# A change to a kernel

A Trainium2 kernel in raw Bass. Each change is traced through the code before it is run; then its result is given, and at the end why.

## The inputs

From the reference program:

~~~python
kernel_name = 'mk_seq_postln_d2_jaxref_r8_2be78f'
~~~

The reference program's inputs, by name, type and shape:

~~~text
L0_attn_x: float32 [1, 1024, 512]
L0_attn_A_log: float32 [512, 16]
L0_attn_D: float32 [512]
L0_attn_x_proj_w: float32 [48, 512]
L0_attn_dt_proj_w: float32 [512, 16]
L0_attn_dt_proj_b: float32 [512]
L0_ffn_W_gate: float16 [1792, 512]
L0_ffn_W_up: float16 [1792, 512]
L0_ffn_W_down: float16 [512, 1792]
L1_attn_wq: float32 [512, 512]
L1_attn_wk: float32 [512, 512]
L1_attn_wv: float32 [512, 512]
L1_attn_wo: float32 [512, 512]
L1_ffn_gate_qweight: int32 [64, 1376]
L1_ffn_gate_scales: float16 [4, 1376]
L1_ffn_gate_zeros: int32 [4, 172]
L1_ffn_up_qweight: int32 [64, 1376]
L1_ffn_up_scales: float16 [4, 1376]
L1_ffn_up_zeros: int32 [4, 172]
L1_ffn_down_qweight: int32 [172, 512]
L1_ffn_down_scales: float16 [11, 512]
L1_ffn_down_zeros: int32 [11, 64]
~~~

## The kernel

This version passes the check below. Parts that the changes do not touch are left out, as marked.

~~~python
import concourse.bass as bass
from concourse import mybir
from contextlib import ExitStack
P = 128
T = 1024
TT = T // P
D = 512
DC = D // P
NS = 16
DTR = 16
F0 = 1792
M0 = F0 // P
F1 = 1376
M1 = (F1 + P - 1) // P
TAIL = F1 - (M1 - 1) * P
NH = 32
HD = D // NH
NP = NH // 2
GH = 4
NG = NH // GH
HALF = 512
EPS = 1e-5
WS = 256.0
PACK = 8
SERIES = 2.0 ** -7
DT_BANK = (4, 6, 4, 4)
TURN_BANK = (2, 4, 4, 4)
SUB = P // 2
LN_BANKS = ((4, 5, 6, 7), (0, 1), (0, 1), (0, 1))
LAG = 4
class Tally:
    def __init__(self, eng, sem):
        self.eng, self.sem, self.at = eng, sem, 0
    def done(self, ins):
        ins.then_inc(self.sem, 1)
        self.at = self.at + 1
        self.eng.wait_ge(self.sem, self.at)
    def loop(self, i, per):
        self.base = self.at
        self.at = self.base + i * per
    def end(self, passes, per):
        self.at = self.base + passes * per
def build(nc, x_fm, a_log, d_skip, xw, dtw, wg0, wu0, wd0, wq, wk, wv, wo,
          w1_q, w1_s, w1_z, ident, fold, mask, cos, sin, shifts, out):
    f32, f16, bf16, i32, u8 = mybir.dt.float32, mybir.dt.float16, mybir.dt.bfloat16, mybir.dt.int32, mybir.dt.uint8
    ALU = mybir.AluOpType
    ACT = mybir.ActivationFunctionType
    AX = mybir.AxisListType.X
    ds = bass.ds
    ctx = ExitStack()
    with ctx:
        arena = ctx.enter_context(nc.sbuf_tensor("arena", [P, 200 * 256], f32))
        def view(kb, cols, dt):
            size = 4 if dt in (f32, i32) else 2
            a = int(kb * 256)
            return arena[:, a:a + cols * size // 4].bitcast(dt) if dt != f32 else arena[:, a:a + cols]
        def small(name, shape, dt=f32):
            return ctx.enter_context(nc.sbuf_tensor(name, shape, dt))
        def sem(name):
            return ctx.enter_context(nc.semaphore(name))
        ps = ctx.enter_context(nc.psum_tensor("ps", [P, 8, HALF], f32))
        def banks(a, n):
            return ps[:, a:a + n, :].rearrange("p b n -> p (b n)")
        xT = view(0, DC * T, f32).rearrange("p (c t) -> p c t", c=DC)
        dt_ = view(16, 2 * T, f32).rearrange("p (c t) -> p c t", c=2)
        dtx = view(32, T, f32)
        dtx_tok = [view(kb, 2 * T, f16).rearrange("p (s q d) -> p s q d", s=2, q=TT) for kb in (36, 40)]
        diag = [view(kb, 2 * TT * SUB, f16).rearrange("p (s q t) -> p s q t", s=2, q=TT)
                for kb in (24, 26, 28, 30, 44, 46, 140, 142, 154, 172, 174, 176, 178, 180, 182, 184)]
        b_tok = view(156, 2 * TT * NS, f16).rearrange("p (s q n) -> p s q n", s=2, q=TT)
        ident64 = view(157, SUB, f16)
        b_rows = view(128, T, f32)
        c_all = view(48, NS * T, f32).rearrange("p (n t) -> p n t", n=NS)
        dA = view(112, 2 * T, f32).rearrange("p (b t) -> p b t", b=2)
        hst = view(120, 2 * T, f32).rearrange("p (b t) -> p b t", b=2)
        hC = [view(kb, T, f32) for kb in (128, 132, 186, 190)]
        sel = view(136, NS * P, bf16).rearrange("p (n m) -> p n m", n=NS)
        bc = view(144, T, bf16)
        rest = view(108, T, f32)
        mid = view(104, T, bf16)
        dt_in = view(146, T, f32)
        e_, log_e, small_e = view(150, T, f32), view(194, T, f32), view(198, T, f16)
        wg0_sb = view(158, DC * F0, f16).rearrange("p (c m) -> p c m", c=DC)
        wu0_sb = view(172, DC * F0, f16).rearrange("p (c m) -> p c m", c=DC)
        wd0_sb = view(186, M0 * D, f16).rearrange("p (m d) -> p m d", m=M0)
        xtok = view(16, TT * D, f32).rearrange("p (i d) -> p i d", i=TT)
# ... lines 87 to 90 left out
        sg = view(104, 2 * T, f32).rearrange("p (b t) -> p b t", b=2)
        h32 = view(112, 2 * T, f32).rearrange("p (b t) -> p b t", b=2)
        wraw = view(0, 2 * DC * D, f32).rearrange("p (b c d) -> p b c d", b=2, c=DC)
        wsp = view(120, 4 * 2 * DC * D, f16).rearrange("p (w s c d) -> p w s c d", w=4, s=2, c=DC)
        ident_sb = small("ident_sb", [P, P])
        fold_sb = small("fold_sb", [P, 2 * NS])
        alog_sb = small("alog_sb", [P, DC, NS])
        negA = small("negA", [P, DC, NS])
        dskip_sb = small("dskip_sb", [P, DC])
        series_sb = small("series_sb", [P, 1])
        square_sb = small("square_sb", [P, 1])
        xw_sb = small("xw_sb", [P, DC, 2 * NS + DTR])
        dtw_sb = small("dtw_sb", [2 * NS + DTR + 1, D])
# ... lines 104 to 115 left out
        def qkv_bank(t, w):
            return (4, 5, 2, 3)[(3 * t + w) % 4]
# ... lines 118 to 150 left out
        LEAD = 9
        BEFORE_TURN = 1
# ... lines 153 to 161 left out
        SEARCH = [(i, dst, slices) for i in range(TT) for dst, slices in max_units(i)]
        UNITS = len(SEARCH) + 1
        BODY = UNITS + 2
        SIDE_FIRST = 0.05
        OUT_AT = 8
# ... lines 167 to 177 left out
        EARLY_TILES = TT - 2
        EARLY = sum(len(max_units(i)) for i in range(EARLY_TILES))
        FIRST_HIGH = next(k for k, (i, _, slices) in enumerate(SEARCH) if slices[0][1] + slices[0][2] > HALF)
        def early_units(t, place):
            units = [k for k, (i, _, _) in enumerate(SEARCH) if i == t - 2]
            return units[2 * place:2 * place + 2]
        def turned_at(steps):
            return steps.index(("turn",))
        def ring_base(g):
            if isinstance(g, int) and g == 0:
                return UNITS + LEAD
            return 2 * UNITS + LEAD - BODY + g * BODY - (LEAD if isinstance(g, int) and g == NG - 1 else 0)
        def exp_units(j):
            return [(a,) for a in range(GH)] if T - P * j > HALF else [(0, 1), (2, 3)]
        EXPS = sum(len(exp_units(j)) for j in range(TT))
        def value_pieces(j):
            return ([(6, P * j, HALF, 0)] if j < 4 else []) + [(7, max(P * j - HALF, 0), HALF, max(HALF - P * j, 0))]
# ... lines 195 to 237 left out
        NB = 2 * DC + DC
# ... lines 239 to 256 left out
        gate1_done, up1_done, silu1_done, h1_done, h1h_done, h1l_done = (
            sem("gate1_done"), sem("up1_done"), sem("silu1_done"), sem("h1_done"), sem("h1h_done"), sem("h1l_done"))
        out_stored = [sem("out_stored0"), sem("out_stored1")]
        ld_xw, ld_small, ld_w0 = sem("ld_xw"), sem("ld_small"), sem("ld_w0")
        ld_x = [sem(f"ld_x{c}") for c in range(DC)]
        ld_wraw = [sem(f"ld_wraw{w}") for w in range(4)]
        sel_built, consts_made = sem("sel_built"), sem("consts_made")
        xp_done, bc_split, dtin_done, negA_done = sem("xp_done"), sem("bc_split"), sem("dtin_done"), sem("negA_done")
        dtl_done, z_abs, softlog, dt_done = sem("dtl_done"), sem("z_abs"), sem("softlog"), sem("dt_done")
        c_bcast, c_kept = sem("c_bcast"), sem("c_kept")
        b_kept, b_turned, b_high, diag_built, ident64_made = (
            sem("b_kept"), sem("b_turned"), sem("b_high"), sem("diag_built"), sem("ident64_made"))
        bc_taken = sem("bc_taken")
        z_pos, dtx_done, dtx_turned, tok_high_done, tok_low_done = (
            sem("z_pos"), sem("dtx_done"), sem("dtx_turned"), sem("tok_high_done"), sem("tok_low_done"))
        dA_done, dbx_done, scan_done, hc_done = sem("dA_done"), sem("dbx_done"), sem("scan_done"), sem("hc_done")
        y_added, y_taken = sem("y_added"), sem("y_taken")
        x_kept = sem("x_kept")
        ln_in, ln_taken, var_done, sdev_done, x_normed = sem("ln_in"), sem("ln_taken"), sem("var_done"), sem("sdev_done"), sem("x_normed")
# ... lines 276 to 282 left out
        def _(sp):
            sp.dma_start(xw_sb[:], xw.rearrange("(c p) r -> p c r", p=P)).then_inc(ld_xw, 16)
            for c in range(DC):
                sp.dma_start(xT[:, c, :], x_fm[c * P:(c + 1) * P, :]).then_inc(ld_x[c], 16)
            for dst, src in ((fold_sb[:], fold), (dtw_sb[2 * NS:, :], dtw), (dskip_sb[:], d_skip),
                             (alog_sb[:], a_log.rearrange("(c p) n -> p c n", p=P)), (ident_sb[:], ident)):
                sp.dma_start(dst, src).then_inc(ld_small, 16)
            sp.dma_start(wg0_sb[:], wg0.rearrange("(c p) m -> p c m", p=P)).then_inc(ld_w0, 16)
            sp.wait_ge(dbx_done, DC * NS)
            sp.dma_start(wu0_sb[:], wu0.rearrange("(c p) m -> p c m", p=P)).then_inc(ld_w0, 16)
            sp.wait_ge(y_added, DC * NS)
            sp.dma_start(wd0_sb[:], wd0.rearrange("(m p) d -> p m d", p=P)).then_inc(ld_w0, 16)
            sp.wait_ge(ln_in, TT)
            for w, src in enumerate((wq, wk, wv, wo)):
                if w >= 2:
# ... lines 298 to 302 left out
            def pad_keys(g, slot, half):
                at = slice(half * HALF, (half + 1) * HALF)
                for b in range(2):
                    sp.dma_start(k_pad[slot][64 * b:64 * b + 64, b::2, at],
                                 k_st[64 * b:64 * b + 64, ds(2 * g, 2), at]).then_inc(k_padded[slot][half], 16)
            def put_rows(g, use):
                sp.wait_ge(ring_read, use)
                for b in range(2):
                    for r in range(2):
                        sp.dma_start(q_st[64 * b + 48:64 * b + 49, ds(2 * g + r, 1), :],
                                     m_row[2 * r + b:2 * r + b + 1, :].unsqueeze(1)).then_inc(m_rows, 16)
            sp.wait_ge(pads_zeroed, 1)
            for i in range(TT):
# ... lines 316 to 340 left out
            def load_tile(m, slot):
                sp.dma_start(w_words[slot][:], w1_q[ds(m, 1)].rearrange("m r n -> (m r) n")).then_inc(ld_w1[slot], 16)
                sp.dma_start(w_scales[slot][:], w1_s[ds(m, 1), :].broadcast_to([P, NB * P])).then_inc(ld_w1[slot], 16)
                sp.dma_start(w_zeros[slot][:], w1_z[ds(m, 1), :].broadcast_to([P, NB * P // PACK])).then_inc(ld_w1[slot], 16)
            sp.wait_ge(v_ringed, NG)
            sp.wait_ge(pv_step, (NG - 1) * TT)
# ... lines 347 to 362 left out
        def _(pe):
            pe.wait_ge(ld_xw, 16)
            for c in range(DC):
                pe.wait_ge(ld_x[c], 16)
                for h in range(2):
                    last = nc.tensor.matmul(banks(6 + h, 1)[0:2 * NS + DTR, :], xw_sb[:, c, :],
                                            xT[:, c, h * HALF:(h + 1) * HALF], start=(c == 0), stop=(c == DC - 1))
            last.then_inc(xp_done, 1)
            def dt_linear(c):
                for h in range(2):
                    last = nc.tensor.matmul(banks(DT_BANK[c] + h, 1), dtw_sb[2 * NS:, c * P:(c + 1) * P],
                                            dt_in[2 * NS:2 * NS + DTR + 1, h * HALF:(h + 1) * HALF], start=True, stop=True)
                last.then_inc(dtl_done, 1)
            def bcast(n):
                for h in range(2):
                    last = nc.tensor.matmul(banks(4 + h, 1), sel[:, n, :], bc[:, h * HALF:(h + 1) * HALF],
                                            start=True, stop=True)
                last.then_inc(c_bcast, 1)
            def add_y(slot, start, stop):
                for h in range(2):
                    for r in range(2):
                        rows = slice(SUB * r, SUB * r + SUB)
                        last = nc.tensor.matmul(ps[SUB * h:SUB * h + SUB, 6 + r, :], ident_sb[rows, rows],
                                                hC[slot][rows, h * HALF:(h + 1) * HALF], start=start, stop=stop)
                last.then_inc(y_added, 1)
            def turn_rows():
                for q in range(TT):
                    last = nc.tensor.transpose(ps[:, 0, q * NS:(q + 1) * NS], b_rows[0:NS, q * P:(q + 1) * P], ident_sb[0:NS, 0:NS])
                last.then_inc(b_turned, 1)
            def turn_dtx(c):
                pe.wait_ge(dtx_done, c + 1)
                for q in range(TT):
                    last = nc.tensor.transpose(ps[:, TURN_BANK[c] + q // 4, (q % 4) * P:(q % 4 + 1) * P], dtx[:, q * P:(q + 1) * P], ident_sb[:])
                last.then_inc(dtx_turned, 1)
            def make_dbx(n, c):
                i = n + NS * c
                if i >= 2:
                    pe.wait_ge(scan_done, i - 1)
                if c == 0:
                    pe.wait_ge(diag_built, n + 1)
                if n == 0:
                    pe.wait_ge(tok_low_done, c + 1)
                for q in range(TT):
                    for k, (s, e) in enumerate(((0, 0), (0, 1), (1, 0))):
                        for r in range(2):
                            rows = slice(SUB * r, SUB * r + SUB)
                            last = nc.tensor.matmul(ps[:, 2 * (i % 2) + r, q * SUB:(q + 1) * SUB], dtx_tok[c % 2][rows, s, q, :],
                                                    diag[n][rows, e, q, :], start=(k == 0), stop=(k == 2))
                last.then_inc(dbx_done, 1)
            pe.wait_ge(dtin_done, 1)
            pe.wait_ge(ld_small, 5 * 16)
            dt_linear(0)
            pe.wait_ge(b_kept, 1)
            turn_rows()
            pe.wait_ge(bc_split, 1)
            dt_linear(1)
            pe.wait_ge(sel_built, 1)
            pe.wait_ge(z_pos, 1)
            bcast(0)
            turn_dtx(0)
            for c in range(DC):
                for n in range(NS):
                    i = n + NS * c
                    make_dbx(n, c)
                    if c == 0 and n + 1 < NS:
                        pe.wait_ge(c_kept, n + 1)
                        bcast(n + 1)
                    if 1 <= c < DC - 1 and n == 1:
                        dt_linear(c + 1)
                    if c + 1 < DC and n == (NS - 1 if c == 0 else 11):
                        if c == 0:
                            pe.wait_ge(c_kept, NS)
                        turn_dtx(c + 1)
                    if i >= LAG:
                        pe.wait_ge(hc_done, i - LAG + 1)
                        if n == LAG:
                            if c:
                                pe.wait_ge(y_taken, c)
                            else:
                                pe.wait_ge(z_pos, 2)
                        add_y(i % 4, n == LAG, n == LAG - 1)
            for n in range(NS - LAG, NS):
                pe.wait_ge(hc_done, (DC - 1) * NS + n + 1)
                add_y(n % 4, False, n == NS - 1)
            def norm_stage(ln, make, turn=True, straight=False, between=None):
                def produce(t, u, first):
                    if not first:
                        pe.wait_ge(ln_taken if ln else x_normed, TT * max(ln - 1, 0) + t + 1 - len(LN_BANKS[ln]))
                    make(t, LN_BANKS[ln][t % 4] if ln == 0 else u).then_inc(ln_in, 1)
                def turn_tile(t, u, first):
                    pe.wait_ge(x_normed, TT * ln + t + 1)
                    if not first:
                        pe.wait_ge(xl_done, TT * ln + t - 1)
                    for c in range(DC):
                        last = nc.tensor.transpose(ps[:, 2 + u, c * P:(c + 1) * P], xn[:, u, c * P:(c + 1) * P], ident_sb[:])
                    last.then_inc(x_turned, 1)
                produce(0, 0, True)
                produce(1, 1, True)
                for t in range(2, TT if straight else 4):
                    produce(t, t % 2, ln == 0 and t < 4)
                    if turn:
                        turn_tile(t - 2, t % 2, t < 4)
                if not straight:
                    with pe.Fori(2, TT // 2) as k:
                        for u in range(2):
                            produce(2 * k + u, u, False)
                            if turn:
                                turn_tile(2 * k + u - 2, u, False)
                if between is not None:
                    between()
                if turn:
                    turn_tile(TT - 2, 0, False)
                    turn_tile(TT - 1, 1, False)
            def turn_residual(t, u):
                for c in range(DC):
                    last = nc.tensor.transpose(ps[:, u, c * P:(c + 1) * P], xT[:, c, t * P:(t + 1) * P], ident_sb[:])
                return last
# ... lines 480 to 486 left out
            def first_projections():
                pe.wait_ge(xl_done, TT + 1)
                pe.wait_ge(w_low, 4)
                project(0, xh, xl, 0, qkv_bank(0, 0), q_proj)
                project(1, xh, xl, 0, qkv_bank(0, 1), k_proj)
# ... lines 492 to 505 left out
            def first_gate_up0():
                pe.wait_ge(ld_w0, 3 * 16)
                pe.wait_ge(xl_done, TT // 2)
                gate_up0(0, 0, (0,), first=True)
# ... lines 510 to 536 left out
            def ring_slot(use, n):
                need = use + n - (n > 0)
                if not isinstance(need, int) or need > 0:
                    pe.wait_ge(ring_read, need)
                return n % 2
# ... lines 542 to 673 left out
            def project_out(t, u):
                pe.wait_ge(ol_done, t + 1)
                return project(3, oh, ol, t, u, None)
# ... lines 677 to 688 left out
            def first_gate_up1():
                pe.wait_ge(w1_low, 1)
                pe.wait_ge(xl_done, 2 * TT + TT // 2)
                gate_up1(0, 0, (0,), first=True)
# ... lines 693 to 714 left out
        def _(act):
# ... lines 716 to 718 left out
            own.done(nc.scalar.activation(negA[:], alog_sb[:], ACT.Exp))
            nc.scalar.mul(negA[:], negA[:], -1.0).then_inc(negA_done, 1)
            act.wait_ge(negA_done, 1)
            act.wait_ge(xp_done, 1)
            act.wait_ge(consts_made, 4)
            nc.scalar.copy(dt_in[2 * NS:2 * NS + DTR, :], banks(6, 2)[2 * NS:2 * NS + DTR, :]).then_inc(dtin_done, 1)
            act.wait_ge(bc_taken, 1)
            nc.scalar.copy(b_rows[0:NS, :].rearrange("p (q r t) -> p r q t", q=TT, r=2),
                           banks(6, 2)[0:NS, :].rearrange("p (r q t) -> p r q t", q=TT, r=2)).then_inc(b_kept, 1)
            def soft_log(c, part):
                if part == 0:
                    act.wait_ge(dtl_done, c + 1)
                    if c:
                        act.wait_ge(dt_done, c)
                    nc.scalar.activation(e_[:], banks(DT_BANK[c], 2), ACT.Abs).then_inc(z_abs, 1)
                    act.wait_ge(z_abs, c + 1)
                    own.done(nc.scalar.activation(e_[:], e_[:], ACT.Exp, scale=-1.0))
                elif part == 1:
                    nc.scalar.activation(dt_[:, c % 2, :], e_[:], ACT.Square, bias=square_sb[:], scale=3.0 ** -0.5).then_inc(softlog, 1)
                    nc.scalar.activation(small_e[:], e_[:], ACT.Relu, bias=series_sb[:], scale=-1.0).then_inc(softlog, 1)
                elif part == 2:
                    nc.scalar.activation(log_e[:], e_[:], ACT.Ln, bias=1.0).then_inc(softlog, 1)
                else:
                    if c:
                        act.wait_ge(dtx_turned, c)
                    nc.scalar.activation(dtx[:], banks(DT_BANK[c], 2), ACT.Relu).then_inc(z_pos, 1)
            def tok_high(c):
                act.wait_ge(dtx_turned, c + 1)
                nc.scalar.copy(dtx_tok[c % 2][:, 0].rearrange("p q d -> p (q d)"), banks(TURN_BANK[c], 2)).then_inc(tok_high_done, 1)
            for part in range(4):
                soft_log(0, part)
            for c in range(DC):
                act.wait_ge(dt_done, c + 1)
                def step(n):
                    i = n + NS * c
                    if i >= 2:
                        act.wait_ge(scan_done, i - 1)
                    nc.scalar.activation(dA[:, i % 2, :], dt_[:, c % 2, :], ACT.Exp, scale=negA[:, c, n:n + 1]).then_inc(dA_done, 1)
                    if c == 0:
                        act.wait_ge(c_bcast, n + 1)
                        nc.scalar.copy(c_all[:, n, :], banks(4, 2)).then_inc(c_kept, 1)
                for n in range(NS):
                    step(n)
                    if c == 0 and n == 0:
                        tok_high(0)
                        soft_log(1, 3)
                    if c + 1 < DC and 2 <= n < (5 if c == 0 else 6):
                        soft_log(c + 1, (0, 1, 2)[n - 2] if c == 0 else (0, 3, 1, 2)[n - 2])
                    if c + 1 < DC and n == (NS - 1 if c == 0 else 11):
                        tok_high(c + 1)
            def norm_stage(ln, turn=True):
                def high(t, u):
                    act.wait_ge(x_turned, TT * ln + t + 1)
                    nc.scalar.copy(XH[ln][:, :, ds(t * P, P)], ps[:, 2 + u, :].rearrange("p (c t) -> p c t", c=DC)).then_inc(xh_done, 1)
                def root(t, u):
                    act.wait_ge(var_done, TT * ln + t + 1)
                    nc.scalar.activation(sdev[:, u:u + 1], vare[:, u:u + 1], ACT.Sqrt).then_inc(sdev_done, 1)
                root(0, 0)
                root(1, 1)
                with act.Fori(0, TT // 2 - 1) as k:
                    for u in range(2):
                        if turn:
                            high(2 * k + u, u)
                        root(2 * k + u + 2, u)
                if turn:
                    high(TT - 2, 0)
                    high(TT - 1, 1)
            XH = {0: xh, 1: xh}
            norm_stage(0)
            def weight_high(w):
                act.wait_ge(ld_wraw[w], 16)
                nc.scalar.mul(wsp[:, w, 0], wraw[:, w % 2], WS).then_inc(w_high, 1)
            def ffn0(m, u, first):
# ... lines 792 to 795 left out
                act.wait_ge(h_done, m + 1)
                nc.scalar.copy(hh[:, m, :], h32[:, u, :]).then_inc(hh_done, 1)
            for m in range(4):
                ffn0(m, m % 2, m < 2)
# ... lines 800 to 809 left out
            def keep_queries(t):
                act.wait_ge(q_turned, t + 1)
                nc.scalar.copy(q_st[:, :, ds(t * P, P)], banks(6, 2).bitcast(f16).rearrange("p (r t) -> p r t", r=NP)).then_inc(q_kept, 1)
# ... lines 813 to 828 left out
            def keep_out(g, use):
                act.wait_ge(pv_step, TT * (g + 1))
                act.wait_ge(ring_read, use)
                nc.scalar.copy(o_raw[:], banks(6, 2)).then_inc(o_kept, 1)
# ... lines 833 to 854 left out
            def high_out(t):
                act.wait_ge(o_turned, t + 1)
                nc.scalar.copy(oh[:, :, t * P:(t + 1) * P], ps[:, 4 + t % 4, :].rearrange("p (c t) -> p c t", c=DC)).then_inc(oh_done, 1)
            for t in range(TT):
                high_out(t)
# ... lines 860 to 868 left out
            def ffn1(m, u, first):
                act.wait_ge(gate1_done, m + 1)
                if not first:
                    act.wait_ge(h1_done, m - 1)
                nc.scalar.activation(sg1[:, u, :], banks(4 - 4 * u, 2), ACT.Silu, scale=1.0 / WS).then_inc(silu1_done, 1)
                act.wait_ge(h1_done, m + 1)
                nc.scalar.copy(h1h[:, m, :], h132[:, u, :]).then_inc(h1h_done, 1)
            weights_high(1, 1, True)
            ffn1(0, 0, True)
# ... lines 878 to 882 left out
                    ffn1(2 * k + u, u, False)
            ffn1(M1 - 1, 0, False)
            norm_stage(3, turn=False)
        @block.gpsimd
        def _(pool):
            for c in range(DC):
                def step(n, u, first):
                    i = n + NS * c
                    pool.wait_ge(scan_done, i + 1)
                    if c == 0:
                        pool.wait_ge(c_kept, n + 1)
                    if not first:
                        pool.wait_ge(y_added, i - 3)
                    nc.gpsimd.tensor_tensor(hC[u][:], hst[:, u % 2, :], c_all[:, n, :], ALU.mult).then_inc(hc_done, 1)
                for n in range(4):
                    step(n, n, c == 0)
                with pool.Fori(1, NS // 4) as k:
                    for u in range(4):
                        step(4 * k + u, u, False)
            def keep(ln):
                with pool.Fori(0, TT // 2) as k:
                    for u in range(2):
                        pool.wait_ge(x_normed, TT * ln + 2 * k + u + 1)
                        nc.gpsimd.tensor_copy(xtok[:, 2 * k + u, :], xn[:, u, :]).then_inc(x_kept, 1)
            keep(0)
            pool.wait_ge(w_low, 4)
            nc.gpsimd.memset(tok_stack[:], 0.0).then_inc(stacks_set, 1)
            pool.wait_ge(stacks_set, 1)
            nc.gpsimd.memset(tok_stack[:, 1, :, 48:49], 1.0).then_inc(stacks_set, 1)
            pool.wait_ge(hl_done, M0)
            pool.wait_ge(up_done, M0)
            for slot in range(2):
                nc.gpsimd.memset(v_ring[slot][:], 1.0).then_inc(v_ones, 1)
            nc.gpsimd.memset(view(112, GH * T // 2, f32), 0.0).then_inc(pads_zeroed, 1)
            keep(1)
            def stack(t):
                for w in range(2):
                    pool.wait_ge(roped, 2 * t + w + 1)
                    nc.gpsimd.tensor_tensor(rot_a[:, w], rot_a[:, w], rot_b[:, w], ALU.add).then_inc(rope_summed, 1)
                for w in range(2):
                    pool.wait_ge(stack_high, 2 * t + w + 1)
                    at = 16 if w == 0 else 32
                    nc.gpsimd.tensor_tensor(tok_stack[:, w, :, at:at + HD], rot_a[:, w], tok_stack[:, w, :, 0:HD],
                                            ALU.subtract).then_inc(stack_low, 1)
            with pool.Fori(0, TT) as t:
                stack(t)
            pool.wait_ge(v_proj, TT)
            nc.gpsimd.memset(view(120, GH * T // 2, f32), 0.0).then_inc(pads_zeroed, 1)
            pool.wait_ge(v_kept, TT)
            pool.wait_ge(v_ones, 2)
            def ring_values(g, slot, first=False):
                if not first:
                    pool.wait_ge(pv_step, TT * (g - 1))
                nc.gpsimd.tensor_copy(v_ring[slot][:, :, :, 0:HD],
                                      v_tok[:, :, ds(g * GH * HD, GH * HD)].rearrange("p i (a d) -> p i a d", a=GH)).then_inc(v_ringed, 1)
# ... lines 938 to 942 left out
            for m in range(2):
                pool.wait_ge(w1_full, m + 1)
                nc.gpsimd.tensor_tensor(w_full[:], w_full[:], w_scales[m][:], ALU.mult).then_inc(w1_scaled, 1)
            keep(2)
            with pool.Fori(1, M1 // 2) as k:
                for u in range(2):
                    pool.wait_ge(w1_full, 2 * k + u + 1)
                    nc.gpsimd.tensor_tensor(w_full[:], w_full[:], w_scales[u][:], ALU.mult).then_inc(w1_scaled, 1)
            pool.wait_ge(w1_full, M1)
            nc.gpsimd.tensor_tensor(w_full[:], w_full[:], w_scales[0][:], ALU.mult).then_inc(w1_scaled, 1)
        @block.vector
        def _(dve):
            own = Tally(dve, dve_own)
            dve.wait_ge(ld_small, 5 * 16)
            nc.vector.tensor_copy(sel[:], fold_sb[:, NS:].unsqueeze(2).broadcast_to([P, NS, P])).then_inc(sel_built, 1)
            nc.vector.tensor_tensor(ident64[:], ident_sb[:, 0:SUB], ident_sb[:, SUB:P], ALU.add).then_inc(ident64_made, 1)
            nc.vector.tensor_scalar(dskip_sb[:], dskip_sb[:], 1.0, None, ALU.add).then_inc(consts_made, 1)
            nc.vector.memset(square_sb[:], -(3.0 ** 0.5) / 4).then_inc(consts_made, 1)
            nc.vector.memset(series_sb[:], SERIES).then_inc(consts_made, 1)
            nc.vector.memset(dt_in[2 * NS:4 * NS, :], 1.0).then_inc(consts_made, 1)
            own.done(nc.vector.memset(bc[:], 0.0))
            dve.wait_ge(xp_done, 1)
            R = 2 * NS
            own.done(nc.vector.tensor_copy(bc[0:R, :], banks(6, 2)[0:R, :]))
            nc.vector.tensor_tensor(rest[0:R, :], banks(6, 2)[0:R, :], bc[0:R, :], ALU.subtract).then_inc(bc_taken, 1)
            dve.wait_ge(bc_taken, 1)
            own.done(nc.vector.tensor_copy(mid[0:R, :], rest[0:R, :]))
            own.done(nc.vector.tensor_copy(bc[R:2 * R, :], mid[0:R, :]))
            nc.vector.tensor_tensor(bc[2 * R:3 * R, :], rest[0:R, :], mid[0:R, :], ALU.subtract).then_inc(bc_split, 1)
            dve.wait_ge(b_turned, 1)
            b_src = ps[:, 0, 0:TT * NS].rearrange("p (q n) -> p q n", q=TT)
            nc.vector.tensor_copy(b_tok[:, 0], b_src).then_inc(b_high, 1)
            dve.wait_ge(b_high, 1)
            nc.vector.tensor_tensor(b_tok[:, 1], b_src, b_tok[:, 0], ALU.subtract).then_inc(b_high, 1)
            dve.wait_ge(b_high, 2)
            dve.wait_ge(ident64_made, 1)
            def build_diag(n):
                mask64 = ident64[:].unsqueeze(1).broadcast_to([P, TT, SUB])
                nc.vector.tensor_tensor(diag[n][:, 0], mask64, b_tok[:, 0, :, n:n + 1].broadcast_to([P, TT, SUB]), ALU.mult)
                nc.vector.tensor_tensor(diag[n][:, 1], mask64, b_tok[:, 1, :, n:n + 1].broadcast_to([P, TT, SUB]),
                                        ALU.mult).then_inc(diag_built, 1)
            def make_dt(c, part):
                d = dt_[:, c % 2, :]
                if part == 0:
                    dve.wait_ge(softlog, 3 * c + 1)
                    own.done(nc.vector.scalar_tensor_tensor(d, d, 13.0 / 16, e_[:], ALU.add, ALU.mult))
                elif part == 1:
                    dve.wait_ge(softlog, 3 * c + 3)
                    own.done(nc.vector.copy_predicated(log_e[:], small_e[:].bitcast(mybir.dt.uint16), d))
                elif part == 2:
                    dve.wait_ge(z_pos, c + 1)
                    nc.vector.tensor_tensor(d, dtx[:], log_e[:], ALU.add).then_inc(dt_done, 1)
                else:
                    dve.wait_ge(dt_done, c + 1)
                    nc.vector.tensor_tensor(dtx[:].rearrange("p (q r t) -> p r q t", q=TT, r=2), d.rearrange("p (r q t) -> p r q t", q=TT, r=2),
                                            xT[:, c, :].rearrange("p (r q t) -> p r q t", q=TT, r=2), ALU.mult).then_inc(dtx_done, 1)
            def tok_low(c):
                dve.wait_ge(tok_high_done, c + 1)
                nc.vector.tensor_tensor(dtx_tok[c % 2][:, 1].rearrange("p q d -> p (q d)"), banks(TURN_BANK[c], 2),
                                        dtx_tok[c % 2][:, 0].rearrange("p q d -> p (q d)"), ALU.subtract).then_inc(tok_low_done, 1)
            def scan(n, c):
                i = n + NS * c
                dve.wait_ge(dA_done, i + 1)
                dve.wait_ge(dbx_done, i + 1)
                if i >= 2:
                    dve.wait_ge(hc_done, i - 1)
                nc.vector.tensor_tensor_scan(hst[:, i % 2, :], dA[:, i % 2, :], banks(2 * (i % 2), 2), 0.0, ALU.mult, ALU.add).then_inc(scan_done, 1)
            def take_y(c):
                dve.wait_ge(y_added, NS * (c + 1))
                for h in range(2):
                    for r in range(2):
                        rows = slice(SUB * r, SUB * r + SUB)
                        at = xT[rows, c, h * HALF:(h + 1) * HALF]
                        last = nc.vector.scalar_tensor_tensor(at, at, dskip_sb[rows, c:c + 1], ps[SUB * h:SUB * h + SUB, 6 + r, :],
                                                              ALU.mult, ALU.add)
                last.then_inc(y_taken, 1)
            build_diag(0)
            build_diag(1)
            for part in range(4):
                make_dt(0, part)
            build_diag(2)
            tok_low(0)
            dve.wait_ge(consts_made, 4)
            for c in range(DC):
                for n in range(NS):
                    if c + 1 < DC and n == (NS - 1 if c == 0 else 13):
                        tok_low(c + 1)
                    scan(n, c)
                    if c and n == 3:
                        take_y(c - 1)
                    if c == 0 and n + 3 < NS:
                        build_diag(n + 3)
                    if c + 1 < DC and 6 <= n < 10:
                        make_dt(c + 1, n - 6)
            take_y(DC - 1)
            def norm_stage(ln, scale, turn=True):
                def bank(t):
                    return banks(LN_BANKS[ln][t % len(LN_BANKS[ln])], 1)
                def take(t):
                    dve.wait_ge(ln_in, TT * ln + t + 1)
                    if scale is None:
                        return
                    dve.wait_ge(x_kept, TT * (ln - 1) + t + 1)
                    src = xtok[:, t, :]
                    if ln == 3:
                        nc.vector.tensor_scalar(o_half[:], bank(t), scale, None, ALU.mult).then_inc(ln_taken, 1)
                        dve.wait_ge(ln_taken, TT * (ln - 1) + t + 1)
                        own.done(nc.vector.tensor_tensor(src, src, o_half[:], ALU.add))
                    else:
                        nc.vector.scalar_tensor_tensor(src, bank(t), scale, src, ALU.mult, ALU.add).then_inc(ln_taken, 1)
                        dve.wait_ge(ln_taken, TT * (ln - 1) + t + 1)
                def stats(t):
                    return nc.vector.bn_stats(st6[:], bank(t) if scale is None else xtok[:, t, :])
                def variance(t, u):
                    own.done(nc.vector.bn_aggr(mv[:, u, :], st6[:]))
                    nc.vector.tensor_scalar(vare[:, u:u + 1], mv[:, u, 1:2], EPS, None, ALU.add).then_inc(var_done, 1)
                def root_taken(t, u):
                    dve.wait_ge(sdev_done, TT * ln + t + 1)
                    own.done(nc.vector.reciprocal(rstd[:], sdev[:, u:u + 1]))
                def normalise(t, u):
                    if ln == 3 and t >= 2:
                        dve.wait_ge(out_stored[u], 16 * (t // 2))
                    elif ln or t >= 2:
                        dve.wait_ge(x_kept, TT * ln + t - 1)
                        if turn or t < 2:
                            dve.wait_ge(x_turned, TT * ln + t - 1)
                    src = bank(t) if scale is None else xtok[:, t, :]
                    nc.vector.tensor_scalar(xn[:, u, :], src, mv[:, u, 0:1], rstd[:], ALU.subtract, ALU.mult).then_inc(x_normed, 1)
                def low(t, u):
                    dve.wait_ge(xh_done, TT * ln + t + 1)
                    nc.vector.tensor_tensor(XL[ln][:, :, ds(t * P, P)], ps[:, 2 + u, :].rearrange("p (c t) -> p c t", c=DC),
                                            XH[ln][:, :, ds(t * P, P)], ALU.subtract).then_inc(xl_done, 1)
                take(0)
                own.done(stats(0))
                variance(0, 0)
                for t in range(TT):
                    u, more = t % 2, t + 1 < TT
                    if more:
                        take(t + 1)
                        own.done(stats(t + 1))
                    if t:
                        dve.wait_ge(x_normed, TT * ln + t)
                    root_taken(t, u)
                    if more:
                        variance(t + 1, 1 - u)
                    normalise(t, u)
                    if turn and t:
                        low(t - 1, 1 - u)
                    if t + 1 == TT and turn:
                        low(TT - 1, 1)
            XH, XL = {0: xh, 1: xh}, {0: xl, 1: xl}
            norm_stage(0, None)
            def weight_low(w):
                dve.wait_ge(w_high, w + 1)
                nc.vector.scalar_tensor_tensor(wsp[:, w, 1], wraw[:, w % 2], WS, wsp[:, w, 0], ALU.mult, ALU.subtract).then_inc(w_low, 1)
# ... lines 1098 to 1123 left out
            def keep_keys(t):
                dve.wait_ge(k_turned, t + 1)
                nc.vector.tensor_copy(k_st[:, :, ds(t * P, P)], banks(6, 2).bitcast(f16).rearrange("p (r t) -> p r t", r=NP)).then_inc(k_kept, 1)
            def maxima(k, use, n):
                _, dst, slices = SEARCH[k]
                w = slices[0][2]
                dve.wait_ge(ring_full, use + n + 1)
                nc.vector.reduce_max(dst, ps[:, n % 2, 0:len(slices) * w].rearrange("p (a w) -> p a w", a=len(slices)), AX).then_inc(ring_read, 1)
# ... lines 1132 to 1185 left out
            def unscaled(m):
                nc.vector.scalar_tensor_tensor(w_full[:], w_nib[:], 1.0, z_nib[:], ALU.subtract, ALU.subtract).then_inc(w1_full, 1)
                dve.wait_ge(w1_full, m + 1)
# ... lines 1189 to 1196 left out
            def low_out(t):
                dve.wait_ge(oh_done, t + 1)
                nc.vector.tensor_tensor(ol[:, :, t * P:(t + 1) * P], ps[:, 4 + t % 4, :].rearrange("p (c t) -> p c t", c=DC),
                                        oh[:, :, t * P:(t + 1) * P], ALU.subtract).then_inc(ol_done, 1)
# ... lines 1201 to 1243 left out
def kernel(**inputs):
# ... lines 1245 to 1282 left out
    for name, a in arrays.items():
        a = np.ascontiguousarray(a)
        feeds[f"in_{name}_dram"] = a
        args.append(nc.dram_tensor(f"in_{name}_dram", a.shape, mybir.dt.from_np(a.dtype), kind="ExternalInput").ap())
    args.append(nc.dram_tensor("out_0_dram", (1, T, D), mybir.dt.float32, kind="ExternalOutput").ap())
# ... lines 1288 to 1291 left out
~~~

## The check

Each version is built for the chip and then run in the instruction-level simulator with its race detector on. The run must end, and the outputs must be finite and agree with the reference within bounds. A version can fail by a data race, a semaphore race, a deadlock, NaN or inf, wrong values, a read of memory that it has not written, or a refusal by the build. The simulator fills memory that was never written with NaN and refuses most reads of bytes that still belong to an earlier tile.

## Change 1, to the kernel above

~~~diff
--- before.py
+++ after.py
@@ -23,7 +23,7 @@
 WS = 256.0
 PACK = 8
 SERIES = 2.0 ** -7
-DT_BANK = (4, 6, 4, 4)
+DT_BANK = (0, 6, 4, 4)
 TURN_BANK = (2, 4, 4, 4)
 SUB = P // 2
 LN_BANKS = ((4, 5, 6, 7), (0, 1), (0, 1), (0, 1))
@@ -66,18 +66,13 @@
         dtx = view(32, T, f32)
         dtx_tok = [view(kb, 2 * T, f16).rearrange("p (s q d) -> p s q d", s=2, q=TT) for kb in (36, 40)]
         diag = [view(kb, 2 * TT * SUB, f16).rearrange("p (s q t) -> p s q t", s=2, q=TT)
-                for kb in (24, 26, 28, 30, 44, 46, 140, 142, 154, 172, 174, 176, 178, 180, 182, 184)]
-        b_tok = view(156, 2 * TT * NS, f16).rearrange("p (s q n) -> p s q n", s=2, q=TT)
-        ident64 = view(157, SUB, f16)
+                for kb in (24, 26, 28, 30, 44, 46, 136, 138, 140, 142, 144, 154, 156, 172, 174, 176)]
         b_rows = view(128, T, f32)
         c_all = view(48, NS * T, f32).rearrange("p (n t) -> p n t", n=NS)
-        dA = view(112, 2 * T, f32).rearrange("p (b t) -> p b t", b=2)
-        hst = view(120, 2 * T, f32).rearrange("p (b t) -> p b t", b=2)
+        dA = [view(kb, T, f32) for kb in (112, 116, 178)]
+        hst = [view(kb, T, f32) for kb in (120, 124, 182)]
         hC = [view(kb, T, f32) for kb in (128, 132, 186, 190)]
-        sel = view(136, NS * P, bf16).rearrange("p (n m) -> p n m", n=NS)
-        bc = view(144, T, bf16)
-        rest = view(108, T, f32)
-        mid = view(104, T, bf16)
+        bc_rows = view(132, T, f32)
         dt_in = view(146, T, f32)
         e_, log_e, small_e = view(150, T, f32), view(194, T, f32), view(198, T, f16)
         wg0_sb = view(158, DC * F0, f16).rearrange("p (c m) -> p c m", c=DC)
@@ -94,6 +89,9 @@
         wsp = view(120, 4 * 2 * DC * D, f16).rearrange("p (w s c d) -> p w s c d", w=4, s=2, c=DC)
         ident_sb = small("ident_sb", [P, P])
         fold_sb = small("fold_sb", [P, 2 * NS])
+        ident64 = small("ident64", [P, SUB], f16)
+        b_tok = small("b_tok", [P, TT, NS], f16)
+        c_dram = nc.dram_tensor("c_rows", [NS, T], f32, kind="Internal").ap()
         alog_sb = small("alog_sb", [P, DC, NS])
         negA = small("negA", [P, DC, NS])
         dskip_sb = small("dskip_sb", [P, DC])
@@ -260,13 +258,14 @@
         ld_xw, ld_small, ld_w0 = sem("ld_xw"), sem("ld_small"), sem("ld_w0")
         ld_x = [sem(f"ld_x{c}") for c in range(DC)]
         ld_wraw = [sem(f"ld_wraw{w}") for w in range(4)]
-        sel_built, consts_made = sem("sel_built"), sem("consts_made")
-        xp_done, bc_split, dtin_done, negA_done = sem("xp_done"), sem("bc_split"), sem("dtin_done"), sem("negA_done")
+        fold_used, consts_made = sem("fold_used"), sem("consts_made")
+        xp_done, dtin_done, negA_done = sem("xp_done"), sem("dtin_done"), sem("negA_done")
         dtl_done, z_abs, softlog, dt_done = sem("dtl_done"), sem("z_abs"), sem("softlog"), sem("dt_done")
-        c_bcast, c_kept = sem("c_bcast"), sem("c_kept")
+        rows_kept, c_stored = sem("rows_kept"), sem("c_stored")
+        c_loaded = [sem(f"c_loaded{n}") for n in range(NS)]
         b_kept, b_turned, b_high, diag_built, ident64_made = (
             sem("b_kept"), sem("b_turned"), sem("b_high"), sem("diag_built"), sem("ident64_made"))
-        bc_taken = sem("bc_taken")
+        b_low = sem("b_low")
         z_pos, dtx_done, dtx_turned, tok_high_done, tok_low_done = (
             sem("z_pos"), sem("dtx_done"), sem("dtx_turned"), sem("tok_high_done"), sem("tok_low_done"))
         dA_done, dbx_done, scan_done, hc_done = sem("dA_done"), sem("dbx_done"), sem("scan_done"), sem("hc_done")
@@ -288,7 +287,12 @@
                              (alog_sb[:], a_log.rearrange("(c p) n -> p c n", p=P)), (ident_sb[:], ident)):
                 sp.dma_start(dst, src).then_inc(ld_small, 16)
             sp.dma_start(wg0_sb[:], wg0.rearrange("(c p) m -> p c m", p=P)).then_inc(ld_w0, 16)
-            sp.wait_ge(dbx_done, DC * NS)
+            sp.wait_ge(rows_kept, 1)
+            sp.dma_start(c_dram, bc_rows[NS:2 * NS, :]).then_inc(c_stored, 16)
+            sp.wait_ge(c_stored, 16)
+            for n in range(NS):
+                sp.dma_start(c_all[:, n, :], c_dram[n:n + 1, :].broadcast_to([P, T])).then_inc(c_loaded[n], 16)
+            sp.wait_ge(hc_done, DC * NS)
             sp.dma_start(wu0_sb[:], wu0.rearrange("(c p) m -> p c m", p=P)).then_inc(ld_w0, 16)
             sp.wait_ge(y_added, DC * NS)
             sp.dma_start(wd0_sb[:], wd0.rearrange("(m p) d -> p m d", p=P)).then_inc(ld_w0, 16)
@@ -373,11 +377,6 @@
                     last = nc.tensor.matmul(banks(DT_BANK[c] + h, 1), dtw_sb[2 * NS:, c * P:(c + 1) * P],
                                             dt_in[2 * NS:2 * NS + DTR + 1, h * HALF:(h + 1) * HALF], start=True, stop=True)
                 last.then_inc(dtl_done, 1)
-            def bcast(n):
-                for h in range(2):
-                    last = nc.tensor.matmul(banks(4 + h, 1), sel[:, n, :], bc[:, h * HALF:(h + 1) * HALF],
-                                            start=True, stop=True)
-                last.then_inc(c_bcast, 1)
             def add_y(slot, start, stop):
                 for h in range(2):
                     for r in range(2):
@@ -387,7 +386,7 @@
                 last.then_inc(y_added, 1)
             def turn_rows():
                 for q in range(TT):
-                    last = nc.tensor.transpose(ps[:, 0, q * NS:(q + 1) * NS], b_rows[0:NS, q * P:(q + 1) * P], ident_sb[0:NS, 0:NS])
+                    last = nc.tensor.transpose(ps[:, 4, q * NS:(q + 1) * NS], b_rows[0:NS, q * P:(q + 1) * P], ident_sb[0:NS, 0:NS])
                 last.then_inc(b_turned, 1)
             def turn_dtx(c):
                 pe.wait_ge(dtx_done, c + 1)
@@ -409,29 +408,23 @@
                             last = nc.tensor.matmul(ps[:, 2 * (i % 2) + r, q * SUB:(q + 1) * SUB], dtx_tok[c % 2][rows, s, q, :],
                                                     diag[n][rows, e, q, :], start=(k == 0), stop=(k == 2))
                 last.then_inc(dbx_done, 1)
-            pe.wait_ge(dtin_done, 1)
             pe.wait_ge(ld_small, 5 * 16)
-            dt_linear(0)
             pe.wait_ge(b_kept, 1)
             turn_rows()
-            pe.wait_ge(bc_split, 1)
+            pe.wait_ge(dtin_done, 1)
+            dt_linear(0)
+            pe.wait_ge(rows_kept, 1)
             dt_linear(1)
-            pe.wait_ge(sel_built, 1)
-            pe.wait_ge(z_pos, 1)
-            bcast(0)
             turn_dtx(0)
             for c in range(DC):
                 for n in range(NS):
                     i = n + NS * c
                     make_dbx(n, c)
-                    if c == 0 and n + 1 < NS:
-                        pe.wait_ge(c_kept, n + 1)
-                        bcast(n + 1)
                     if 1 <= c < DC - 1 and n == 1:
                         dt_linear(c + 1)
                     if c + 1 < DC and n == (NS - 1 if c == 0 else 11):
                         if c == 0:
-                            pe.wait_ge(c_kept, NS)
+                            pe.wait_ge(diag_built, NS)
                         turn_dtx(c + 1)
                     if i >= LAG:
                         pe.wait_ge(hc_done, i - LAG + 1)
@@ -440,6 +433,7 @@
                                 pe.wait_ge(y_taken, c)
                             else:
                                 pe.wait_ge(z_pos, 2)
+                                pe.wait_ge(z_abs, 2)
                         add_y(i % 4, n == LAG, n == LAG - 1)
             for n in range(NS - LAG, NS):
                 pe.wait_ge(hc_done, (DC - 1) * NS + n + 1)
@@ -722,9 +716,8 @@
             act.wait_ge(xp_done, 1)
             act.wait_ge(consts_made, 4)
             nc.scalar.copy(dt_in[2 * NS:2 * NS + DTR, :], banks(6, 2)[2 * NS:2 * NS + DTR, :]).then_inc(dtin_done, 1)
-            act.wait_ge(bc_taken, 1)
-            nc.scalar.copy(b_rows[0:NS, :].rearrange("p (q r t) -> p r q t", q=TT, r=2),
-                           banks(6, 2)[0:NS, :].rearrange("p (r q t) -> p r q t", q=TT, r=2)).then_inc(b_kept, 1)
+            act.wait_ge(b_kept, 1)
+            nc.scalar.copy(bc_rows[0:2 * NS, :], banks(6, 2)[0:2 * NS, :]).then_inc(rows_kept, 1)
             def soft_log(c, part):
                 if part == 0:
                     act.wait_ge(dtl_done, c + 1)
@@ -751,19 +744,18 @@
                 act.wait_ge(dt_done, c + 1)
                 def step(n):
                     i = n + NS * c
-                    if i >= 2:
-                        act.wait_ge(scan_done, i - 1)
-                    nc.scalar.activation(dA[:, i % 2, :], dt_[:, c % 2, :], ACT.Exp, scale=negA[:, c, n:n + 1]).then_inc(dA_done, 1)
-                    if c == 0:
-                        act.wait_ge(c_bcast, n + 1)
-                        nc.scalar.copy(c_all[:, n, :], banks(4, 2)).then_inc(c_kept, 1)
+                    if i >= 3:
+                        act.wait_ge(scan_done, i - 2)
+                    nc.scalar.activation(dA[i % 3][:], dt_[:, c % 2, :], ACT.Exp, scale=negA[:, c, n:n + 1]).then_inc(dA_done, 1)
                 for n in range(NS):
                     step(n)
                     if c == 0 and n == 0:
                         tok_high(0)
                         soft_log(1, 3)
-                    if c + 1 < DC and 2 <= n < (5 if c == 0 else 6):
-                        soft_log(c + 1, (0, 1, 2)[n - 2] if c == 0 else (0, 3, 1, 2)[n - 2])
+                    if c == 0 and 1 <= n < 4:
+                        soft_log(1, n - 1)
+                    elif c and c + 1 < DC and 2 <= n < 6:
+                        soft_log(c + 1, (0, 3, 1, 2)[n - 2])
                     if c + 1 < DC and n == (NS - 1 if c == 0 else 11):
                         tok_high(c + 1)
             def norm_stage(ln, turn=True):
@@ -886,19 +878,14 @@
         @block.gpsimd
         def _(pool):
             for c in range(DC):
-                def step(n, u, first):
+                for n in range(NS):
                     i = n + NS * c
                     pool.wait_ge(scan_done, i + 1)
                     if c == 0:
-                        pool.wait_ge(c_kept, n + 1)
-                    if not first:
+                        pool.wait_ge(c_loaded[n], 16)
+                    if i >= 4:
                         pool.wait_ge(y_added, i - 3)
-                    nc.gpsimd.tensor_tensor(hC[u][:], hst[:, u % 2, :], c_all[:, n, :], ALU.mult).then_inc(hc_done, 1)
-                for n in range(4):
-                    step(n, n, c == 0)
-                with pool.Fori(1, NS // 4) as k:
-                    for u in range(4):
-                        step(4 * k + u, u, False)
+                    nc.gpsimd.tensor_tensor(hC[i % 4][:], hst[i % 3][:], c_all[:, n, :], ALU.mult).then_inc(hc_done, 1)
             def keep(ln):
                 with pool.Fori(0, TT // 2) as k:
                     for u in range(2):
@@ -954,32 +941,26 @@
         def _(dve):
             own = Tally(dve, dve_own)
             dve.wait_ge(ld_small, 5 * 16)
-            nc.vector.tensor_copy(sel[:], fold_sb[:, NS:].unsqueeze(2).broadcast_to([P, NS, P])).then_inc(sel_built, 1)
             nc.vector.tensor_tensor(ident64[:], ident_sb[:, 0:SUB], ident_sb[:, SUB:P], ALU.add).then_inc(ident64_made, 1)
             nc.vector.tensor_scalar(dskip_sb[:], dskip_sb[:], 1.0, None, ALU.add).then_inc(consts_made, 1)
             nc.vector.memset(square_sb[:], -(3.0 ** 0.5) / 4).then_inc(consts_made, 1)
             nc.vector.memset(series_sb[:], SERIES).then_inc(consts_made, 1)
             nc.vector.memset(dt_in[2 * NS:4 * NS, :], 1.0).then_inc(consts_made, 1)
-            own.done(nc.vector.memset(bc[:], 0.0))
             dve.wait_ge(xp_done, 1)
-            R = 2 * NS
-            own.done(nc.vector.tensor_copy(bc[0:R, :], banks(6, 2)[0:R, :]))
-            nc.vector.tensor_tensor(rest[0:R, :], banks(6, 2)[0:R, :], bc[0:R, :], ALU.subtract).then_inc(bc_taken, 1)
-            dve.wait_ge(bc_taken, 1)
-            own.done(nc.vector.tensor_copy(mid[0:R, :], rest[0:R, :]))
-            own.done(nc.vector.tensor_copy(bc[R:2 * R, :], mid[0:R, :]))
-            nc.vector.tensor_tensor(bc[2 * R:3 * R, :], rest[0:R, :], mid[0:R, :], ALU.subtract).then_inc(bc_split, 1)
+            nc.vector.tensor_copy(b_rows[0:NS, :].rearrange("p (q r t) -> p r q t", q=TT, r=2),
+                                  banks(6, 2)[0:NS, :].rearrange("p (r q t) -> p r q t", q=TT, r=2)).then_inc(b_kept, 1)
             dve.wait_ge(b_turned, 1)
-            b_src = ps[:, 0, 0:TT * NS].rearrange("p (q n) -> p q n", q=TT)
-            nc.vector.tensor_copy(b_tok[:, 0], b_src).then_inc(b_high, 1)
+            b_all = ps[:, 4, 0:TT * NS].rearrange("p (q n) -> p q n", q=TT)
+            b_rest = ps[:, 4, TT * NS:2 * TT * NS].rearrange("p (q n) -> p q n", q=TT)
+            nc.vector.tensor_copy(b_tok[:], b_all).then_inc(b_high, 1)
             dve.wait_ge(b_high, 1)
-            nc.vector.tensor_tensor(b_tok[:, 1], b_src, b_tok[:, 0], ALU.subtract).then_inc(b_high, 1)
-            dve.wait_ge(b_high, 2)
+            nc.vector.tensor_tensor(b_rest, b_all, b_tok[:], ALU.subtract).then_inc(b_low, 1)
+            dve.wait_ge(b_low, 1)
             dve.wait_ge(ident64_made, 1)
             def build_diag(n):
                 mask64 = ident64[:].unsqueeze(1).broadcast_to([P, TT, SUB])
-                nc.vector.tensor_tensor(diag[n][:, 0], mask64, b_tok[:, 0, :, n:n + 1].broadcast_to([P, TT, SUB]), ALU.mult)
-                nc.vector.tensor_tensor(diag[n][:, 1], mask64, b_tok[:, 1, :, n:n + 1].broadcast_to([P, TT, SUB]),
+                nc.vector.tensor_tensor(diag[n][:, 0], mask64, b_all[:, :, n:n + 1].broadcast_to([P, TT, SUB]), ALU.mult)
+                nc.vector.tensor_tensor(diag[n][:, 1], mask64, b_rest[:, :, n:n + 1].broadcast_to([P, TT, SUB]),
                                         ALU.mult).then_inc(diag_built, 1)
             def make_dt(c, part):
                 d = dt_[:, c % 2, :]
@@ -1004,9 +985,9 @@
                 i = n + NS * c
                 dve.wait_ge(dA_done, i + 1)
                 dve.wait_ge(dbx_done, i + 1)
-                if i >= 2:
-                    dve.wait_ge(hc_done, i - 1)
-                nc.vector.tensor_tensor_scan(hst[:, i % 2, :], dA[:, i % 2, :], banks(2 * (i % 2), 2), 0.0, ALU.mult, ALU.add).then_inc(scan_done, 1)
+                if i >= 3:
+                    dve.wait_ge(hc_done, i - 2)
+                nc.vector.tensor_tensor_scan(hst[i % 3][:], dA[i % 3][:], banks(2 * (i % 2), 2), 0.0, ALU.mult, ALU.add).then_inc(scan_done, 1)
             def take_y(c):
                 dve.wait_ge(y_added, NS * (c + 1))
                 for h in range(2):
@@ -1016,12 +997,13 @@
                         last = nc.vector.scalar_tensor_tensor(at, at, dskip_sb[rows, c:c + 1], ps[SUB * h:SUB * h + SUB, 6 + r, :],
                                                               ALU.mult, ALU.add)
                 last.then_inc(y_taken, 1)
-            build_diag(0)
-            build_diag(1)
+            for n in range(2):
+                build_diag(n)
             for part in range(4):
                 make_dt(0, part)
             build_diag(2)
             tok_low(0)
+            build_diag(3)
             dve.wait_ge(consts_made, 4)
             for c in range(DC):
                 for n in range(NS):
@@ -1030,8 +1012,8 @@
                     scan(n, c)
                     if c and n == 3:
                         take_y(c - 1)
-                    if c == 0 and n + 3 < NS:
-                        build_diag(n + 3)
+                    if c == 0 and n + 4 < NS:
+                        build_diag(n + 4)
                     if c + 1 < DC and 6 <= n < 10:
                         make_dt(c + 1, n - 6)
             take_y(DC - 1)
~~~

### Trace

1. Hunks in order.
- `DT_BANK[0]` moves from 4 to 0.
- The diag list moves. `dA` and `hst` become lists of three, with third slots at 178 and 182. `sel`, `bc`, `rest` and `mid` go; `bc_rows` (132) arrives.
- `ident64` and `b_tok` become small tensors. `c_dram` is new.
- Semaphores: `fold_used`, `rows_kept`, `c_stored`, `c_loaded[16]` and `b_low` come; `sel_built`, `bc_split`, `c_bcast`, `c_kept` and `bc_taken` go.
- SP stores C rows, then broadcasts them into `c_all`; wu0 now waits on `hc_done`.
- PE: `bcast` goes, `turn_rows` uses bank 4, and the waits change.
- ACT copies `bc_rows`, writes `dA` in a ring of 3, and runs `soft_log(1, ..)` one step earlier.
- Pool is unrolled, with `c_loaded` waits.
- DVE makes `b_rows`, keeps `b_rest` in PSUM, runs diag four ahead and scans with rings of 3.

2. Arena map in KiB. Each diag is 2·8·64·2 = 2048 bytes. The slots 24–32, 44–48, 136–146, 154–158 and 172–178 count 4+2+5+2+3 = 16. Neighbours: `dt_in` 146–150, `e_` 150–154, wg0 158–172 (4·1792·2 = 14336 bytes). `dA[2]` is 178–182, `hst[2]` 182–186, `hC` 186–194, `log_e` 194–198. `c_all` is 48–112. Sharers alive near each other include `b_rows` with `hC[0]`, `bc_rows` with `hC[1]`, and wu0 172–186 with diag 13–15, `dA[2]` and `hst[2]`. Small tensors grow by 128 + 256 bytes; no total can be formed.

3. Can wu0 land on live data? `sp.wait_ge(hc_done, DC * NS)` needs all 64 pool products, so every `hst[2]` read is over. Each product waited `scan_done`, so `dA[2]` reads are over, and each scan waited `dbx_done`, so diag reads are over. The move from `dbx_done` to `hc_done` is what covers the third ring slots.

4. Can `hC[1]` overwrite `bc_rows` while the store reads it? Pool at i=1 has waited `c_loaded[0]` and `c_loaded[1]` at 16, and SP issues those loads only after `c_stored` 16. Pool i=0 writes `hC[0]` over `b_rows` after `scan_done` 1. That follows `dbx_done` 1, on PE behind `turn_rows`, and matmuls complete in program order.

5. C path. `bc_rows[0:2 * NS]` is written before `rows_kept`; SP then stores partitions 16–31, the C half. The Trainium skill's page "DMA: Bandwidth & Descriptors" says a DMA reading what an earlier one wrote must wait on the first one's completion semaphore. `sp.wait_ge(c_stored, 16)` does that. Each load has its own semaphore, so no sum of partial increments can satisfy another's wait. Row n broadcasts over 128 partitions in natural time order, as the old matmul gave. The scan reads two banks r=0,1 as the two time halves, so its order is also natural.

6. Banks 6,7 after the projection. ACT reads partitions 32–47 while DVE copies 0–15. Is that a collision? "PSUM — Partial Sum Buffer" of the Trainium skill counts collisions per bank and 32-partition quadrant; these are quadrants 1 and 0. ACT reads 0–31 only after `act.wait_ge(b_kept, 1)`. `dt_linear(1)` overwrites 6,7 after `dtin_done` and `rows_kept`, which covers all three readers.

7. Banks 0,1. `dt_linear(0)` writes them; ACT reads with Abs and Relu. First overwriter is `make_dbx(0,0)`, waiting `tok_low_done` 1. That follows `tok_high(0)`, which sits behind `dt_done` 1 and hence `z_pos` 1; Abs is earlier under `z_abs` 1. Ordered.

8. Bank 4. `turn_rows` fills columns 0–127, and DVE writes `b_rest` in 128–255 as fp32, a 4-byte write. Each `tensor_tensor` there has one PSUM input: `b_all` with `b_tok` in SBUF, or `b_all`/`b_rest` with `ident64` in SBUF. DVE reads the bank until diag 15, built after scan 11. Which PE or ACT access falls inside? `bcast` is gone, `dt_linear(1)` is in 6,7 and dbx uses 0–3. `turn_dtx(1)` takes 4,5 behind `pe.wait_ge(diag_built, NS)`. `dt_linear(2)` follows `make_dbx(0,1)`, which waited `tok_low_done` 2. The read-after-writes have `b_high` 1 and `b_low` 1.
Values: output `diag[n][:, 0]` rounds B to f16, equal to `b_tok`; `b_rest` is B minus that. The split is unchanged.

9. Removed `c_kept` and `c_bcast` waits. `soft_log(1, 3)` reads banks 6,7 without waiting `dtl_done` 2. Did `c_bcast` order it? It did; now `tok_high(0)` just before it waits `dtx_turned` 1. `turn_dtx(0)` is issued after `dt_linear(1)` on PE, whose matmuls complete in order, so the data is there. At the other end, `add_y` for i=0 overwrites 6,7 at PE i=4. ACT's Abs for c=1 at n=1 must be over, and the added `pe.wait_ge(z_abs, 2)` with `z_pos` 2 states it.

10. Earlier `soft_log(1, 0..2)` at n=1,2,3. `e_` is rewritten after `dt_done` 1, so `make_dt(0,0)` has read it. `log_e` and `small_e` readers also precede `dt_done` 1. `dt_` slot 1 had no user. DVE needs `softlog` 4 and 6 at n=6,7; ACT gives them by n=3.

11. Rings.
- `dA`: at i=3 ACT waits `scan_done` 1, slot 0 read. At i=30 it waits 28, so scan 27 is over. At i=63 it waits 61, scan 60.
- `hst`: scan i waits `hc_done` i-2, so product i-3 is over: i=3 gives 1, i=63 gives 61.
- `hC`: pool i=4 waits `y_added` 1, i=63 waits 60, freeing i-4.
- dbx banks keep two slots: `scan_done` i-1 frees scan i-2.

12. Deadlock search.
- Start: DVE `b_kept` → PE `turn_rows`; ACT `dtin_done` precedes its `b_kept` wait, then `rows_kept`. PE runs `dt_linear(0)` and (1), ACT makes softlog, DVE makes dtx, PE turns it, ACT tok_high, DVE tok_low, scan 0.
- At PE i=4, `make_dbx` needs `scan_done` 3 and `diag_built` 5, built after scan 0. `add_y` needs `hc_done` 1, which needs `c_loaded[0]`; SP has no dependency on PE i=4. Pool i=4 then gets `y_added` 1. Scan 7 needs `hc_done` 5, available.
- At c=0, n=15, PE needs `scan_done` 14, `diag_built` 16 and `dtx_done` 2, all before DVE's `tok_low(1)`. ACT step 15 needs `scan_done` 13.
- At c≥1, n=3, `take_y` needs `add_y` of the last n, issued at PE n=3 after a dbx that needs scan n=1. PE n=4 waits `y_taken` afterwards. No cycle.

13. Remaining. Net semaphores +15; part of the list is left out, so no total is formed. `fold_used` has no user, which is harmless. `dt_in` ones precede its copy through `consts_made` 4. The wd0 load at 186–200 still waits `y_added` 64, behind `hC` and `log_e` use. Left-out lines (kernel, tiles, stack) are not judged.

14. Weighing. No fault was found. The riskiest new access is DVE holding B in bank 4 across the first chunk, with `turn_dtx(1)` writing there later; `pe.wait_ge(diag_built, NS)` closes it. Next is Abs against `add_y`, closed by `z_abs` 2. The leftover doubt is the unseen semaphore and space totals. The forecast is a pass.

Verdict before the run: it passes the check (chance of passing: 87 in 100).

### Result

The version passed the check. It also gave the right result on a Trainium2 chip.

## Why change 1 passed

A near version failed with a data race:

~~~text
PsumBankConflict: PSUM bank conflict (core 0): PE WRITE(ps) and the earlier Activation READ(ps) both use PSUM bank 6, partitions 0-31, and nothing orders them: the earlier instruction is Activation instruction #16 and engine PE is only synchronized with Activation instructions through #15.
Prior Instruction I-8975 : ACT Activation wait:S[dt_done]>=1 out=[dt.float32@arena_set+38400:[[51200, 128], [1, 1024]]] in=[dt.float32@ps_set+3072:[[4096, 128], [1, 1024]], 0, 1, 0] func=ActivationFunctionType.Abs  update:S[z_abs]++1
[cut]
~~~

From that version to this one:

~~~diff
--- before.py
+++ after.py
@@ -434,4 +434,5 @@
                             else:
                                 pe.wait_ge(z_pos, 2)
+                                pe.wait_ge(z_abs, 2)
                         add_y(i % 4, n == LAG, n == LAG - 1)
             for n in range(NS - LAG, NS):
@@ -752,6 +753,8 @@
                         tok_high(0)
                         soft_log(1, 3)
-                    if c + 1 < DC and 2 <= n < (5 if c == 0 else 6):
-                        soft_log(c + 1, (0, 1, 2)[n - 2] if c == 0 else (0, 3, 1, 2)[n - 2])
+                    if c == 0 and 1 <= n < 4:
+                        soft_log(1, n - 1)
+                    elif c and c + 1 < DC and 2 <= n < 6:
+                        soft_log(c + 1, (0, 3, 1, 2)[n - 2])
                     if c + 1 < DC and n == (NS - 1 if c == 0 else 11):
                         tok_high(c + 1)
~~~

The easiest place to break is the second chunk's `ACT.Abs` on banks 6 and 7 against the first `add_y`. PE issues that `add_y` at i = 4 and overwrites bank 6 behind `hc_done` 1 and `z_pos` 2.

In the older kernel, `pe.wait_ge(c_kept, n + 1)` also held PE behind ACT's progress. At n = 3 it needed four C copies, the last of them after `soft_log(1, 0)` at n = 2. This change removes `c_kept`.

The near version kept Abs at n = 2, after the third `dA` activation. At i = 4 PE's `make_dbx` waits `scan_done` 3, which reaches only that third `dA`, likely the message's #15. The Abs is #16, named in the message with `z_abs` as its update. PE's write to bank 6 was therefore unordered with it.

This version closes the pair twice. `pe.wait_ge(z_abs, 2)` orders it directly. `soft_log(1, n - 1)` now issues Abs at n = 1, before the third `dA`, so `scan_done` 3 covers it too, ACT being strict FIFO by the skill page. Either edit alone is not run.

The rule comes from the message: two engines on one bank and quadrant need an order. The PSUM page says the same for the chip. The chip run separately gave the right result.

The trace in hindsight. Step 9 decides it: it places `add_y` for product 0 at PE i = 4, puts the Abs at n = 1, and closes the pair with `z_abs` 2 beside `z_pos` 2. It does not mention the second protection, through the third `dA` and `scan_done` 3. Step 14 ranks bank 4 above this pair, while the near version's run shows this pair is the one that broke. The recounts agree: 16 diag slots, net 15 semaphores (20 added, 5 removed), scan waits of 1 at i = 3 and 61 at i = 63, and diag 15 built after scan 11. The open space and semaphore totals of steps 2, 13 and 14, which rested on left-out lines, are settled by the build.

To carry over. When a change removes a semaphore that paced two engines, list every PSUM read it ordered incidentally. For each, find the exact instruction the remaining waits reach, since a read issued one instruction later is unprotected.
